# Fewer partial-sum rows in the routed FFN accumulation, with finer-grained ordering of list lengths, coefficients and gathered rows ahead of the node loop

A Trainium2 kernel in raw Bass, reviewed for correctness before it was run.

## The reference

~~~python
import numpy as np
import jax
import jax.numpy as jnp
def _softmax(x, axis=-1):
    return jax.nn.softmax(x, axis=axis)
def _gelu(x):
    return jax.nn.gelu(x, approximate=True)
def _silu(x):
    return jax.nn.silu(x)
def _sigmoid(x):
    return jax.nn.sigmoid(x)
def _layernorm(x, axis=-1, eps=1e-05):
    m = jnp.mean(x, axis=axis, keepdims=True)
    v = jnp.var(x, axis=axis, keepdims=True)
    return (x - m) / jnp.sqrt(v + eps)
def _scatter_add(tgt, idx, src, axis=0):
    return tgt.at[idx].add(src)
def _segment_sum(src, seg, n):
    return jax.ops.segment_sum(src, seg, n)
kernel_name = 'mk_adj_ffn_d1_adj_r2_9a0968'
def setup_inputs(seed: int=0):
    np.random.seed(seed)
    _w = jnp.asarray
    def _rec_inputs():
        import jax
        import jax.numpy as jnp
        _gk = jax.random.key(seed)
        x = -0.001547 + 1.001 * jax.random.normal(jax.random.fold_in(_gk, 1), (512, 128), jnp.float32)
        _w = (1.0 + jnp.arange(512, dtype=jnp.float32)) ** (-0.5)
        _w = _w / _w.mean()
        _pij = jnp.clip(0.03125 * _w[:, None] * _w[None, :], 0.0, 1.0)
        _a = jax.random.uniform(jax.random.fold_in(_gk, 2), (512, 512)) < _pij
        adj = _a.astype(jnp.int32)
        return (x, adj)
    x, adj = _rec_inputs()
    def _L0_gnn_setup():
        import jax, jax.numpy as jnp
        import numpy as np
        BT, BN, D, H = (512, 512, 128, 8)
        DH = D // H
        key = jax.random.key(seed)
        ks = jax.random.split(key, 16)
        s = 1.0 / np.sqrt(D)
        return {'h_target': jax.random.normal(ks[0], (BT, D), jnp.float32), 'h_neigh': jax.random.normal(ks[1], (BN, D), jnp.float32), 'adjacency': jax.random.randint(ks[2], (BT, BN), 0, 2, jnp.int32), 'edge_types': jax.random.randint(ks[3], (BT, BN), 0, 2, jnp.int32), 'Wq': jax.random.normal(ks[4], (D, D), jnp.float32) * s, 'bq': jnp.zeros((D,), jnp.float32), 'Wk': jax.random.normal(ks[5], (D, D), jnp.float32) * s, 'bk': jnp.zeros((D,), jnp.float32), 'Wv': jax.random.normal(ks[6], (D, D), jnp.float32) * s, 'bv': jnp.zeros((D,), jnp.float32), 'Wo': jax.random.normal(ks[7], (D, D), jnp.float32) * s, 'bo': jnp.zeros((D,), jnp.float32), 'E': jax.random.normal(ks[8], (2, D), jnp.float32)}
    _L0_gnn_all = _L0_gnn_setup()
    _L0_gnn_in = {k: v for k, v in _L0_gnn_all.items() if k in ('h_neigh', 'Wq', 'bq', 'Wk', 'bk', 'Wv', 'bv', 'Wo', 'bo', 'E')}
    del _L0_gnn_all
    def _L0_ffn_setup():
        import jax, jax.numpy as jnp
        import numpy as np
        INPUT_WIDTH = 128
        DEPTH = 7
        OUTPUT_WIDTH = 128
        N_NODES = 2 ** (DEPTH + 1) - 1
        key = jax.random.key(seed)
        k_x, k_w1, k_w2 = jax.random.split(key, 3)
        init1 = 1.0 / np.sqrt(INPUT_WIDTH)
        x = jax.random.normal(k_x, (2, 512, INPUT_WIDTH), dtype=jnp.float32)
        w1s = jax.random.uniform(k_w1, (N_NODES, INPUT_WIDTH), jnp.float32, -init1, init1)
        b1s = jnp.zeros((N_NODES,), jnp.float32)
        w2s = jax.random.uniform(k_w2, (N_NODES, INPUT_WIDTH, OUTPUT_WIDTH), jnp.float32, -init1, init1)
        b2s = jnp.zeros((N_NODES, OUTPUT_WIDTH), jnp.float32)
        return {'x': x, 'w1s': w1s, 'b1s': b1s, 'w2s': w2s, 'b2s': b2s}
    _L0_ffn_all = _L0_ffn_setup()
    _L0_ffn_in = {k: v for k, v in _L0_ffn_all.items() if k in ('w1s', 'b1s', 'w2s', 'b2s')}
    del _L0_ffn_all
    return {'x': x, 'adj': adj, 'L0_gnn_h_neigh': _L0_gnn_in['h_neigh'], 'L0_gnn_Wq': _L0_gnn_in['Wq'], 'L0_gnn_bq': _L0_gnn_in['bq'], 'L0_gnn_Wk': _L0_gnn_in['Wk'], 'L0_gnn_bk': _L0_gnn_in['bk'], 'L0_gnn_Wv': _L0_gnn_in['Wv'], 'L0_gnn_bv': _L0_gnn_in['bv'], 'L0_gnn_Wo': _L0_gnn_in['Wo'], 'L0_gnn_bo': _L0_gnn_in['bo'], 'L0_gnn_E': _L0_gnn_in['E'], 'L0_ffn_w1s': _L0_ffn_in['w1s'], 'L0_ffn_b1s': _L0_ffn_in['b1s'], 'L0_ffn_w2s': _L0_ffn_in['w2s'], 'L0_ffn_b2s': _L0_ffn_in['b2s']}
def reference(x, adj, L0_gnn_h_neigh, L0_gnn_Wq, L0_gnn_bq, L0_gnn_Wk, L0_gnn_bk, L0_gnn_Wv, L0_gnn_bv, L0_gnn_Wo, L0_gnn_bo, L0_gnn_E, L0_ffn_w1s, L0_ffn_b1s, L0_ffn_w2s, L0_ffn_b2s):
    import jax
    import jax.numpy as jnp
    def _L0_gnn_ref(h_target, h_neigh, adjacency, edge_types, Wq, bq, Wk, bk, Wv, bv, Wo, bo, E):
        import jax, jax.numpy as jnp
        import numpy as np
        BT, BN, D, H = (512, 512, 128, 8)
        DH = D // H
        Bt, d = h_target.shape
        Bn = h_neigh.shape[0]
        msg = h_neigh[None, :, :] + E[edge_types]
        q = (h_target @ Wq.T + bq).reshape(Bt, H, DH)
        k = (msg @ Wk.T + bk).reshape(Bt, Bn, H, DH)
        v = (msg @ Wv.T + bv).reshape(Bt, Bn, H, DH)
        scores = jnp.einsum('bhd,bnhd->bhn', q, k) / np.sqrt(DH).astype(np.float32)
        mask = adjacency[:, None, :] == 0
        scores = jnp.where(mask, jnp.float32(-1000000000.0), scores)
        attn = jax.nn.softmax(scores, axis=-1)
        attn = jnp.where(mask, jnp.float32(0.0), attn)
        out = jnp.einsum('bhn,bnhd->bhd', attn, v).reshape(Bt, d)
        return out @ Wo.T + bo
    def _L0_ffn_ref(x, w1s, b1s, w2s, b2s):
        import jax, jax.numpy as jnp
        import numpy as np
        INPUT_WIDTH = 128
        DEPTH = 7
        OUTPUT_WIDTH = 128
        N_NODES = 2 ** (DEPTH + 1) - 1
        B, S, D = x.shape
        flat_x = x.reshape(B * S, D)
        T = flat_x.shape[0]
        current = jnp.zeros((T,), dtype=jnp.int32)
        all_nodes = []
        all_logits = []
        for _ in range(DEPTH + 1):
            all_nodes.append(current)
            score = jnp.einsum('td,td->t', flat_x, w1s[current]) + b1s[current]
            all_logits.append(score)
            choice = ((jnp.sign(score) + 1.0) / 2.0).astype(jnp.int32)
            current = current * 2 + choice + 1
        logits = jnp.stack(all_logits, axis=1)
        path_weights = jax.nn.gelu(jnp.abs(logits), approximate=False)
        out = jnp.zeros((T, OUTPUT_WIDTH), dtype=x.dtype)
        for i in range(DEPTH + 1):
            nodes_i = all_nodes[i]
            t_i = jnp.einsum('td,tdo->to', flat_x, w2s[nodes_i]) + b2s[nodes_i]
            out = out + t_i * path_weights[:, i][:, None]
        return out.reshape(B, S, OUTPUT_WIDTH)
    x = x + _L0_gnn_ref(_layernorm(x, axis=-1), L0_gnn_h_neigh, adj, adj, L0_gnn_Wq, L0_gnn_bq, L0_gnn_Wk, L0_gnn_bk, L0_gnn_Wv, L0_gnn_bv, L0_gnn_Wo, L0_gnn_bo, L0_gnn_E)
    x = x + _L0_ffn_ref(_layernorm(x, axis=-1)[None], L0_ffn_w1s, L0_ffn_b1s, L0_ffn_w2s, L0_ffn_b2s)[0]
    return x
_drawn_inputs = setup_inputs
def setup_inputs(seed=0):
    import zlib
    import numpy as np
    out = dict(_drawn_inputs(seed))
    spreads = {'L0_gnn_bq': (0.0, 0.1),
     'L0_gnn_bk': (0.0, 0.1),
     'L0_gnn_bv': (0.0, 0.1),
     'L0_gnn_bo': (0.0, 0.1),
     'L0_ffn_b1s': (0.0, 0.1),
     'L0_ffn_b2s': (0.0, 0.1)}
    factors = {}
    for name, (base, spread) in spreads.items():
        noise = np.random.default_rng([zlib.crc32(name.encode()), seed]).standard_normal(out[name].shape)
        drawn = base * np.exp(spread * noise) if base else spread * noise
        out[name] = jnp.asarray(drawn.astype(out[name].dtype))
    for name, factor in factors.items():
        out[name] = (out[name] * factor).astype(out[name].dtype)
    return out
~~~

## The kernel before

This version passed the check below.

Parts that the change does not touch are left out, as marked.

~~~python
from contextlib import ExitStack
import concourse.bass as bass
from concourse import mybir
F32 = mybir.dt.float32
I32 = mybir.dt.int32
F16 = mybir.dt.float16
BF16 = mybir.dt.bfloat16
AX_X = mybir.AxisListType.X
ALU = mybir.AluOpType
ACT = mybir.ActivationFunctionType
P = 128
N_TOK = 512
N_NEIGH = 512
D = 128
HEADS = 8
DH = D // HEADS
TILES = N_TOK // P
NT = N_NEIGH // P
UNITS = TILES * HEADS
DEPTH = 7
LEVELS = DEPTH + 1
NODES = 2 ** LEVELS - 1
NODES_PAD = 2 ** LEVELS
LEAVES = 2 ** DEPTH
LEAF0 = LEAVES - 1
EPS = 1e-5
MASKED = 1e9
SCALE = float(DH) ** -0.5
RING = 4
W2_PARTS = 4
HALF = 4
STEP = 2 * HALF
DVE_BANKS = (0, 2, 3, 5, 7)
ACT_BANKS = (1, 4, 6)
DVE_SUMS = 3
POOL_SUMS = 2
SUMS = DVE_SUMS + POOL_SUMS
BIAS_BANK = 7
SUMMED_AFTER = ((), (0, 1), (2,), (3,))
STORED_AFTER = ((), (), (0, 1), (2, 3))
LAG = 2
QUAD = 4
SLOTS = 2 * QUAD
V_COLS = 32
TINY = 1e-30
LATE = (2, 6)
WARM_UP = 12
PARTS = 3
SIDE = 2
BANDS = 4
BAND = P // BANDS
PRODUCTS = ((0, 0), (0, 1), (1, 2))
SPLIT_AT = 3 * (NODES_PAD // W2_PARTS)
Q_SLICES = ((0, P), (P, N_TOK))
TILE_SLICES = tuple((lo // P, hi // P) for lo, hi in Q_SLICES)
GROUPS = ((0, 2), (2, 4))
WQ, WK, WV, WO = 0, SIDE, 2 * SIDE, 2 * SIDE + 1
BQ, BK, EDGE = 0, SIDE, 2 * SIDE
BIASES = 2 * D + NODES
BV, BO, B1 = 0, D, 2 * D
def entry_registers(engine, name):
    return [engine.alloc_register(f"{name}{i}") for i in range(STEP)]
def first_entries(engine, entry, nodes, s):
    engine.reg_load(entry[HALF:], nodes[0:1, s * NODES_PAD:s * NODES_PAD + HALF])
def entries_ahead(nc, engine, entry, nodes, at):
    at = nc.s_assert_within(at + HALF, HALF, TILES * NODES_PAD + HALF - STEP,
                            skip_runtime_bounds_check_because="at is a multiple of STEP inside the lists")
    engine.reg_load(entry, nodes[0:1, bass.ds(at, STEP)])
def node_at(engine, entry, j):
    return engine.snap(entry[(j + HALF) % STEP], min_val=0, max_val=NODES * D) // D
def list_entries(nc, engine, nodes, at):
    at = nc.s_assert_within(at, 0, TILES * NODES_PAD - STEP,
                            skip_runtime_bounds_check_because="at is a multiple of STEP inside the lists")
    _, found = nc.values_load_multi_w_load_instructions(
        nodes[0:1, bass.ds(at, STEP)], engines=(engine,), min_val=0, max_val=NODES * D,
        skip_runtime_bounds_check_because="entries are D times node numbers, D times NODES past the list's end")
    return found
def list_lengths(nc, engine, entries):
    _, lengths = nc.values_load_multi_w_load_instructions(
        entries[0:1, 0:TILES], engines=(engine,), min_val=STEP, max_val=NODES_PAD)
    return lengths
def tile_turns(eng, lengths, entry, nodes, turn, after):
    start = STEP
    for s in range(TILES):
        end = eng.snap(lengths[s] + start)
        if entry is not None:
            first_entries(eng, entry, nodes, s)
        with eng.Fori(start, end, STEP) as e:
            turn(s, e, e - start + s * NODES_PAD)
        after(s, end)
        start = end
def gnn_ffn_kernel(nc, x, adj, neigh_t, w_t, cols, rows, w1_t, w2_t, b2, x1_rows, out):
    with ExitStack() as ctx:
        def sb(name, shape, dt=F32):
            return ctx.enter_context(nc.sbuf_tensor(name, shape, dt))
        def ps(name):
            return ctx.enter_context(nc.psum_tensor(name, [P, 512], F32))
        def sem(name):
            return ctx.enter_context(nc.semaphore(name))
        def view(tensor, lo, size, dt, pattern, **dims):
            return tensor.rearrange("p a n -> p (a n)").bitcast(dt)[:, lo:lo + size].rearrange(pattern, **dims)
        w2 = sb("w2", [P, NODES_PAD, D])
        x_sb = sb("x_sb", [P, TILES, D])
        mask = sb("mask", [P, TILES, N_NEIGH], BF16)
# ... lines 105 to 112 left out
        row_sb = sb("row_sb", [P, BIASES])
        w1_sb = sb("w1_sb", [P, NODES])
        b2_sb = sb("b2_sb", [P, 2, D])
        ident = sb("ident", [P, P])
        ones_h = sb("ones_h", [P, P], F16)
        before = sb("before", [P, P], F16)
        count_row = sb("count_row", [P, N_TOK], F16)
        tile_row = sb("tile_row", [P, TILES + 1])
        node_col = sb("node_col", [P, 2], F16)
        token_col = sb("token_col", [P, TILES], F16)
        mhalf = sb("mhalf", [P, TILES])
        zero_col = sb("zero_col", [P, 1])
        stats = sb("stats", [P, TILES, 6])
        mv = sb("mv", [P, TILES, 2])
        veps = sb("veps", [P, TILES])
        rstd = sb("rstd", [P, TILES])
        row_room = sb("row_room", [P, 2 * TILES * D + HALF])
        row_pair = row_room[:, 0:2 * TILES * D].rearrange("p (i n) -> p i n", i=2)
        h_sb, o_sb = (row_pair[:, i, :].rearrange("p (t d) -> p t d", d=D) for i in range(2))
        h_t = sb("h_t", [P, N_TOK])
        early = sb("early", [P, SUMS + 1, TILES * D])
        v_st = sb("v_st", [P, NT, HEADS, V_COLS])
        prob = sb("prob", [P, RING, N_NEIGH])
        prob_t = sb("prob_t", [P, 2, N_NEIGH])
        negmax = sb("negmax", [P, TILES, HEADS])
        psums = sb("psums", [P, TILES, HEADS])
        o_t = sb("o_t", [P, N_TOK])
        x1 = sb("x1", [P, TILES, D])
        h_p = sb("h_p", [P, TILES, 2, D], F16)
        sides = sb("sides", [P, TILES, LEAVES, 2], F16)
        path = sb("path", [P, TILES, NODES_PAD], F16)
        path_s = sb("path_s", [P, TILES, NODES_PAD], F16)
        picked = sb("picked", [P, TILES, LEVELS])
        picked_p = sb("picked_p", [P, TILES, PARTS, LEVELS], BF16)
        weight_s = sb("weight_s", [P, TILES, LEVELS])
        leaf_count = sb("leaf_count", [P, P], F16)
        pos = sb("pos", [P, TILES])
        from_tile = sb("from_tile", [P, TILES, TILES + 1], F16)
        coef = sb("coef", [P, TILES, NODES_PAD])
        turned_up = sb("turned_up", [1, TILES], I32)
        scaled_sb = sb("scaled_sb", [P, len(ACT_BANKS), D])
        active_h = sb("active_h", [P, 2, TILES], F16)
        active = sb("active", [P, 2 * TILES])
        rank = sb("rank", [P, 2 * TILES])
        counts_sb = sb("counts_sb", [P, 2, TILES + 1])
        entries = sb("entries", [1, TILES], I32)
        token_s = sb("token_s", [P, TILES], I32)
        k_st = view(early[:], 0, 2 * SIDE * N_NEIGH, BF16, "p (i g n) -> p i g n", i=2, g=SIDE)
        q_st = view(early[:], 2 * SIDE * N_NEIGH, 3 * SIDE * N_TOK, BF16, "p (i g n) -> p i g n", i=3, g=SIDE)
        spare = w2[:, SPLIT_AT:, :]
        adj_sb = view(spare, 0, TILES * N_NEIGH, I32, "p (t n) -> p t n", n=N_NEIGH)
# ... lines 164 to 184 left out
        s_ps = ctx.enter_context(nc.psum_tensor("s_ps", [P, 4, 512], F32))
# ... lines 186 to 207 left out
        q_done, q_moved, q_first, q_second, q_mixed, q_third = (
            [sem(f"{what}{i}") for i in range(len(Q_SLICES))]
            for what in ("q_done", "q_moved", "q_first", "q_second", "q_mixed", "q_third"))
        scored, masked, exped, turned, summed = (
            sem("scored"), sem("masked"), sem("exped"), sem("turned"), sem("summed"))
        moved = [sem(f"moved{i}") for i in range(2)]
        o_out, o_back, o_scaled, o_moved = sem("o_out"), sem("o_back"), sem("o_scaled"), sem("o_moved")
        vstep = sem("vstep")
        o_turned, ot_ready, projected, x1_ready = (
            sem("o_turned"), sem("ot_ready"), sem("projected"), sem("x1_ready"))
        h_split, x1_out, node_scored, path_ready, leaves_counted, leaf_count_ready = (
            sem("h_split"), sem("x1_out"), sem("node_scored"), sem("path_ready"), sem("leaves_counted"),
            sem("leaf_count_ready"))
        placed, perm_ready, path_sorted, path_s_ready, h_sorted, hs_ready = (
            sem("placed"), sem("perm_ready"), sem("path_sorted"), sem("path_s_ready"), sem("h_sorted"),
            sem("hs_ready"))
        pos_ready, counts_moved, tokens_moved = sem("pos_ready"), sem("counts_moved"), sem("tokens_moved")
        tokens_sorted, counted, active_ready, ranked, chosen_ready, listed, lists_ready = (
            sem("tokens_sorted"), sem("counted"), sem("active_ready"), sem("ranked"), sem("chosen_ready"),
            sem("listed"), sem("lists_ready"))
        picked_ready, weighted, picked_split, weight_sorted, coef_ready, coef_turned, coef_t_ready = (
            sem("picked_ready"), sem("weighted"), sem("picked_split"), sem("weight_sorted"), sem("coef_ready"),
            sem("coef_turned"), sem("coef_t_ready"))
        x1_sorted, biased, bias_moved, acc_zero, zero_ready = (
            sem("x1_sorted"), sem("biased"), sem("bias_moved"), sem("acc_zero"), sem("zero_ready"))
        multiplied = [sem(f"multiplied{j}") for j in range(STEP)]
        added = [sem(f"added{i}") for i in range(len(DVE_BANKS))]
        scaled, pooled = ([sem(f"{what}{i}") for i in range(len(ACT_BANKS))] for what in ("scaled", "pooled"))
        tile_done, stored = sem("tile_done"), sem("stored")
        def emptied(j):
            return added[DVE_BANKS.index(j)] if j in DVE_BANKS else scaled[ACT_BANKS.index(j)]
        def moved_before(u):
            return (u + 1) // 2, u // 2
        block = ctx.enter_context(nc.Block())
        @block.sync
        def _(sp):
# ... lines 244 to 247 left out
            sp.dma_start(b2_sb[:, 0, :], b2[0:P, :]).then_inc(b2_in, 16)
            sp.dma_start(b2_sb[0:NODES - P, 1, :], b2[P:NODES, :]).then_inc(b2_in, 16)
            sp.wait_ge(adj_in, 16)
            sp.wait_ge(w1_in, 16)
            per = NODES_PAD // W2_PARTS
            for i in range(W2_PARTS):
                n0, n1 = i * per, min((i + 1) * per, NODES)
                if n0 == SPLIT_AT:
                    sp.wait_ge(summed, UNITS // QUAD)
# ... lines 257 to 259 left out
        def _(pool):
            nc.gpsimd.memset(ident[:], 0.0).then_inc(consts, 1)
            nc.gpsimd.memset(mhalf[:], -0.5).then_inc(consts, 1)
            pool.wait_ge(consts, 1)
            nc.gpsimd.affine_select(out=ident[:], in_=ident[:], compare_op=ALU.not_equal, fill=1.0,
                                    base=0, pattern=[[-1, P]], channel_multiplier=1).then_inc(consts, 1)
# ... lines 266 to 268 left out
            nc.gpsimd.memset(v_st[:], 0.0).then_inc(v_room, 1)
            pool.wait_ge(v_room, 1)
            nc.gpsimd.memset(v_st[:, :, :, DH:DH + 1], 1.0).then_inc(v_room, 1)
            pool.wait_ge(consts, 3)
            for i, (t0, t1) in enumerate(TILE_SLICES):
                pool.wait_ge(veps_ready, i + 1)
                nc.gpsimd.tensor_tensor(rstd[:, t0:t1], veps[:, t0:t1], mhalf[:, t0:t1], ALU.pow
                                        ).then_inc(rstd_ready, 1)
            pool.wait_ge(q_first[1], 1)
            nc.gpsimd.tensor_tensor(q_st[:, 1, :, P:], q_f[:, :, P:], q_st[:, 0, :, P:], ALU.subtract
                                    ).then_inc(q_second[1], 1)
            pool.wait_ge(row_in, 16)
            pool.wait_ge(h_ready, 2)
            nc.gpsimd.tensor_tensor(x_sb[:], x_sb[:], row_sb[:, BO:BO + D].unsqueeze(1).to_broadcast([P, TILES, D]),
                                    ALU.add).then_inc(x_biased, 1)
            nc.gpsimd.memset(ones_h[:], 1.0).then_inc(consts2, 1)
            nc.gpsimd.memset(w2[:, NODES:NODES_PAD, :], 0.0).then_inc(consts2, 1)
            nc.gpsimd.memset(path[:], 0.0).then_inc(consts2, 1)
            nc.gpsimd.memset(before[:], 1.0).then_inc(consts2, 1)
            pool.wait_ge(consts2, 4)
            nc.gpsimd.memset(path[:, :, 0:1], 1.0).then_inc(consts2, 1)
            nc.gpsimd.affine_select(out=before[:], in_=before[:], compare_op=ALU.is_gt, fill=0.0,
# ... lines 291 to 293 left out
            nc.gpsimd.iota(tile_row[:], [[P, TILES + 1]], base=0, channel_multiplier=0,
                           allow_small_or_imprecise_dtypes=True).then_inc(consts2, 1)
            nc.gpsimd.iota(node_col[:], [[P, 2]], base=-NODES, channel_multiplier=1,
                           allow_small_or_imprecise_dtypes=True).then_inc(consts2, 1)
            nc.gpsimd.iota(token_col[:], [[P, TILES]], base=0, channel_multiplier=1,
                           allow_small_or_imprecise_dtypes=True).then_inc(consts2, 1)
            for i, (t0, t1) in enumerate(GROUPS):
                pool.wait_ge(veps_ready, 3 + i)
                nc.gpsimd.tensor_tensor(rstd[:, t0:t1], veps[:, t0:t1], mhalf[:, t0:t1], ALU.pow
                                        ).then_inc(rstd_ready, 1)
            for i in range(len(ACT_BANKS)):
                pool.sem_inc(pooled[i], STEP)
            pool.wait_ge(x1_out, 16)
            pool.wait_ge(tokens_moved, 1)
            for t in range(TILES):
                nc.gpsimd.indirect_dma_start(out=acc[:, 0, t, :], out_offset=None, in_=x1_rows,
                                             in_offset=bass.IndirectOffsetOnAxis(ap=token_s[:, t:t + 1], axis=0)
                                             ).then_inc(x1_sorted, 16)
            pool.wait_ge(lists_ready, 2)
            pool.wait_ge(acc_zero, SUMS - 1)
            def add_scaled(s, e, at):
                for i in range(len(ACT_BANKS)):
                    pool.wait_ge(scaled[i], e + STEP)
                    if i + POOL_SUMS < len(ACT_BANKS):
                        pool.wait_ge(pooled[i + POOL_SUMS], e)
                    if i >= POOL_SUMS:
                        pool.wait_ge(pooled[i - POOL_SUMS], e + STEP)
                    mine = acc[:, DVE_SUMS + i % POOL_SUMS, s, :]
                    nc.gpsimd.tensor_tensor(mine, mine, scaled_sb[:, i, :], ALU.add).then_inc(pooled[i], STEP)
            def store(s, end):
                for tile in STORED_AFTER[s]:
                    pool.wait_ge(tile_done, tile + 1)
                    nc.gpsimd.indirect_dma_start(out=out, out_offset=bass.IndirectOffsetOnAxis(
                        ap=token_s[:, tile:tile + 1], axis=0), in_=result[:, tile, :], in_offset=None
                                                 ).then_inc(stored, 16)
            tile_turns(nc.gpsimd, list_lengths(nc, pool.engine, entries), None, nodes, add_scaled, store)
            pool.wait_ge(stored, 16 * TILES)
        @block.scalar
        def _(act):
            act.dma_start(col_sb[:], cols).then_inc(col_in, 16)
            act.dma_start(w_sb[:], w_t.rearrange("p (m o) -> p m o", o=D)).then_inc(w_in, 16)
            act.preload_act_table(ACT.Exp)
            act.dma_start(row_sb[:], rows.to_broadcast([P, BIASES])).then_inc(row_in, 16)
            act.dma_start(w1_sb[:], w1_t).then_inc(w1_in, 16)
            def keys(g):
# ... lines 339 to 343 left out
            def key_second(g):
                act.wait_ge(k_first[g], 2)
                nc.scalar.activation(k_1[:, g, :], k_r[:, g, :], ACT.Copy).then_inc(k_second[g], 1)
            def query(i, g, bank):
                lo, hi = Q_SLICES[i]
# ... lines 349 to 351 left out
            def query_first(i):
                lo, hi = Q_SLICES[i]
                act.wait_ge(q_moved[i], SIDE)
                nc.scalar.activation(q_st[:, 0, :, lo:hi], q_f[:, :, lo:hi], ACT.Copy).then_inc(q_first[i], 1)
            act.wait_ge(col_in, 16)
            keys(0)
# ... lines 358 to 367 left out
            for u in range(UNITS + LAG):
                v = u - LAG
                if v >= 0 and v % 2 == 0:
                    act.wait_ge(turned, v + 1)
                    if v >= SLOTS:
                        act.wait_ge(summed, (v - SLOTS) // QUAD + 1)
                    nc.scalar.activation(slots[v % SLOTS], turn_ps[0][:], ACT.Copy).then_inc(moved[0], 1)
                if u < UNITS:
                    t, h = divmod(u, HEADS)
# ... lines 377 to 388 left out
            values_out(TILES - 1)
            for i, (t0, t1) in enumerate(GROUPS):
                act.wait_ge(o_turned, i + 1)
                nc.scalar.activation(o_t[:, t0 * P:t1 * P], turn_ps[i][:, t0 * P:t1 * P], ACT.Copy
                                     ).then_inc(ot_ready, 1)
            act.wait_ge(x1_ready, len(GROUPS))
            act.dma_start(x1_rows.rearrange("(t p) d -> p t d", p=P), x1[:]).then_inc(x1_out, 16)
            for i, (t0, t1) in enumerate(GROUPS):
                act.wait_ge(h_turned, 3 + i)
                nc.scalar.activation(h_t[:, t0 * P:t1 * P], turn_ps[i][:, t0 * P:t1 * P], ACT.Copy
                                     ).then_inc(ht_ready, 1)
            act.preload_act_table(ACT.Gelu)
            act.wait_ge(zero_ready, 1)
            act.wait_ge(summed, UNITS // QUAD)
            for j in range(1, SUMS):
                nc.scalar.activation(acc[:, j], zero_col[:].unsqueeze(2).to_broadcast([P, TILES, D]), ACT.Copy
                                     ).then_inc(acc_zero, 1)
            act.wait_ge(picked_ready, 1)
            nc.scalar.activation(picked[:], picked[:], ACT.Abs).then_inc(weighted, 1)
            act.wait_ge(weighted, 1)
            nc.scalar.activation(picked[:], picked[:], ACT.Gelu).then_inc(weighted, 1)
            act.wait_ge(path_sorted, 1)
            nc.scalar.activation(path_s[:], s_ps[:, 2:4, :].rearrange("p b (s n) -> p (b s) n", n=NODES_PAD),
                                 ACT.Copy).then_inc(path_s_ready, 1)
            act.wait_ge(listed, 1)
            nc.scalar.activation(nodes[:, 0:TILES * NODES_PAD], s_ps[0:1, 0:2, :].rearrange("p a n -> p (a n)"), ACT.Copy,
                                 bias=float(NODES * D), scale=float(D)).then_inc(lists_ready, 1)
            act.wait_ge(h_sorted, 1)
            nc.scalar.activation(hs_t[:], turn_ps[1][:], ACT.Copy).then_inc(hs_ready, 1)
            act.wait_ge(lists_ready, 2)
            lengths = list_lengths(nc, act.engine, entries)
            for c in range(2):
                act.wait_ge(coef_turned, c + 1)
                nc.scalar.activation(coef_t[:, c, :], (turn_ps[1], misc_ps)[c][:], ACT.Copy
                                     ).then_inc(coef_t_ready, 1)
            for i in range(len(ACT_BANKS)):
                act.sem_inc(scaled[i], STEP)
            entry = entry_registers(nc.scalar, "entry_act")
            def scale(s, e, at):
                for i, j in enumerate(ACT_BANKS):
                    if i and ACT_BANKS[i - 1] < HALF <= j:
                        entries_ahead(nc, nc.scalar, entry, nodes, at)
                    act.wait_ge(multiplied[j], e)
                    act.wait_ge(pooled[i], e)
                    nc.scalar.activation(scaled_sb[:, i, :], product_ps[j], ACT.Copy,
                                         scale=coef[:, s, bass.ds(node_at(nc.scalar, entry, j), 1)]
                                         ).then_inc(scaled[i], STEP)
            def move_biases(s, end):
                if s < len(GROUPS):
                    t0, t1 = GROUPS[s]
                    act.wait_ge(biased, s + 1)
                    nc.scalar.activation(acc[:, SUMS, t0:t1], misc_ps[:, t0 * D:t1 * D].rearrange(
                        "p (t d) -> p t d", d=D), ACT.Copy).then_inc(bias_moved, 1)
            tile_turns(nc.scalar, lengths, entry, nodes, scale, move_biases)
        @block.tensor
        def _(pe):
# ... lines 445 to 474 left out
            def scores(pair):
# ... lines 476 to 492 left out
                for i, (k, q) in enumerate(PRODUCTS):
                    for u in units:
# ... lines 495 to 499 left out
                        if i == len(PRODUCTS) - 1:
                            ins.then_inc(scored, 1)
            def weighted_values(quad, m):
                t, g = divmod(quad, 2)
# ... lines 504 to 619 left out
            for s in range(TILES):
                last = by_order(turn_ps[0][:, s:s + 1], s, lambda t: [token_col[:, t:t + 1]])
            last.then_inc(tokens_sorted, 1)
            for s in range(TILES):
                last = by_order(s_ps[:, 2 + s // 2, (s % 2) * NODES_PAD:(s % 2 + 1) * NODES_PAD], s,
                                lambda t: [path[:, t, :]])
            last.then_inc(path_sorted, 1)
# ... lines 627 to 633 left out
            pe.wait_ge(picked_split, 2 * PARTS - 1)
            pe.wait_ge(counts_moved, 1)
            for s in range(TILES):
                last = by_order(aux_ps[:, s * PARTS * LEVELS:(s + 1) * PARTS * LEVELS], s,
                                lambda t: [picked_p[:, t].rearrange("p i l -> p (i l)")])
            last.then_inc(weight_sorted, 1)
            pe.wait_ge(h_split, 2)
            for t in range(TILES):
                for i in range(2):
                    last = nc.tensor.matmul(turn_ps[1][:], h_p[:, t, i, :], perm[:, t, :],
                                            start=(t == 0 and i == 0), stop=(t == TILES - 1 and i == 1))
            last.then_inc(h_sorted, 1)
            for i in range(W2_PARTS):
                pe.wait_ge(w2_in[i], 16)
            pe.wait_ge(b2_in, 32)
            pe.wait_ge(lists_ready, 2)
            lengths = list_lengths(nc, pe.engine, entries)
            pe.wait_ge(tokens_moved, 1)
            pe.wait_ge(hs_ready, 1)
            pe.wait_ge(coef_ready, 1)
            for c in range(2):
                transposes((turn_ps[1], misc_ps)[c], coef[:, :, c * P:(c + 1) * P], coef_turned)
            w2_flat = w2[:].rearrange("p n o -> p (n o)")
            def products(s, e, at):
                found = list_entries(nc, pe.engine, nodes, at)
                for j in range(STEP):
                    pe.wait_ge(emptied(j), e)
                    if s == 0 and j == HALF:
                        pe.wait_ge(coef_t_ready, 2)
                    if j == BIAS_BANK and 1 <= s <= len(GROUPS):
                        pe.wait_ge(bias_moved, s)
                    nc.tensor.matmul(product_ps[j], hs_t[:, s * P:(s + 1) * P],
                                     w2_flat[:, bass.ds(found[j], D)], start=True, stop=True
                                     ).then_inc(multiplied[j], STEP)
            def biases(s, end):
                if s < len(GROUPS):
                    pe.wait_ge(emptied(BIAS_BANK), end)
                    for tile in range(*GROUPS[s]):
                        for c in range(2):
                            last = nc.tensor.matmul(misc_ps[:, tile * D:(tile + 1) * D],
                                                    coef_t[:, c, tile * P:(tile + 1) * P], b2_sb[:, c, :],
                                                    start=(c == 0), stop=(c == 1))
                    last.then_inc(biased, 1)
            tile_turns(nc.tensor, lengths, None, nodes, products, biases)
        @block.vector
        def _(dve):
            steps = [0]
            def then(ins):
                steps[0] += 1
                ins.then_inc(vstep, 1)
                dve.wait_ge(vstep, steps[0])
            def statistics(src, t0=0, t1=TILES):
# ... lines 686 to 690 left out
                then(ins)
                nc.vector.tensor_scalar(veps[:, t0:t1], mv[:, t0:t1, 1], EPS, None, ALU.add).then_inc(veps_ready, 1)
            def normalise(src, nth, t0=0, t1=TILES):
                dve.wait_ge(rstd_ready, nth)
                for t in range(t0, t1):
                    ins = nc.vector.tensor_scalar(h_sb[:, t, :], src[:, t, :], mv[:, t, 0:1],
                                                  rstd[:, t:t + 1], ALU.subtract, ALU.mult)
                ins.then_inc(h_ready, 1)
            def split(src, parts, done, at=0):
                for i in range(len(parts)):
# ... lines 701 to 712 left out
            then(nc.vector.tensor_scalar(odd[:], lane[:], BAND // 2, None, ALU.bitwise_and))
            nc.vector.tensor_scalar(from_odd[:], odd[:], 0.0, -1.0, ALU.is_gt, ALU.mult).then_inc(sides_ready, 1)
            nc.vector.tensor_scalar(from_even[:], odd[:], 0.0, -1.0, ALU.is_equal, ALU.mult).then_inc(sides_ready, 1)
            for i in range(len(DVE_BANKS)):
                dve.sem_inc(added[i], STEP)
            dve.wait_ge(col_in, 16)
            nc.vector.tensor_scalar(bq_scaled[:], col_sb[:, BQ:BQ + SIDE], -SCALE, None, ALU.mult).then_inc(bq_ready, 1)
            dve.wait_ge(x_in, 16)
            for t0, t1 in TILE_SLICES:
                statistics(x_sb, t0, t1)
            dve.wait_ge(neigh_in, 16)
            nc.vector.tensor_scalar(msg[:], msg[:], col_sb[:, EDGE:EDGE + 1], None, ALU.add).then_inc(msg_ready, 1)
            def turn_back(i, bank):
                lo, hi = Q_SLICES[i]
# ... lines 727 to 765 left out
            nc.vector.tensor_tensor(v_st[:, :, :, 0:DH], score_ps[2].rearrange("p (m h c) -> p m h c", h=HEADS, c=DH),
                                    row_sb[:, BV:BV + D].rearrange("p (h c) -> p h c", c=DH).unsqueeze(1
                                    ).to_broadcast([P, NT, HEADS, DH]), ALU.add).then_inc(v_ready, 1)
            def normalise_values(t):
                dve.wait_ge(o_back, t + 1)
# ... lines 771 to 778 left out
            for u in range(UNITS + LAG):
# ... lines 780 to 803 left out
                if v >= 0 and v % 2 == 1:
                    dve.wait_ge(turned, v + 1)
                    if v >= SLOTS:
                        dve.wait_ge(summed, (v - SLOTS) // QUAD + 1)
                    nc.vector.tensor_copy(slots[v % SLOTS], turn_ps[1][:]).then_inc(moved[1], 1)
                if u >= 15 and (u - 15) % HEADS == 0:
                    normalise_values((u - 15) // HEADS)
# ... lines 811 to 836 left out
            for l in range(DEPTH):
# ... lines 838 to 841 left out
                if l < DEPTH - 1:
                    then(ins)
            ins.then_inc(path_ready, 1)
            dve.wait_ge(leaves_counted, 1)
            nc.vector.tensor_copy(leaf_count[:], aux_ps[:, 0:1].to_broadcast([P, P])).then_inc(leaf_count_ready, 1)
            then(nc.vector.tensor_tensor(scores_b[:, :, LEAF0:NODES], node_scores[:, :, LEAF0:NODES],
                                         b1[:, :, LEAF0:NODES].to_broadcast([P, TILES, LEAVES]), ALU.add))
# ... lines 849 to 858 left out
            for t in range(TILES):
                ins = nc.vector.tensor_scalar(perm[:, t, :], count_row[:], pos[:, t:t + 1], None, ALU.is_equal)
            ins.then_inc(perm_ready, 1)
            dve.wait_ge(counted, 1)
            counts = aux_ps[:, 0:2 * (TILES + 1)].rearrange("p (c t) -> p c t", c=2)
# ... lines 864 to 867 left out
            then(nc.vector.tensor_tensor(active[:].rearrange("p (c t) -> p c t", c=2), counts_sb[:, :, 0:TILES],
                                         counts_sb[:, :, 1:], ALU.is_gt))
            for l in range(LEVELS):
                ins = nc.vector.tensor_reduce(picked[:, :, l], prod[:, :, 2 ** l - 1:2 ** (l + 1) - 1], AX_X, ALU.add)
            ins.then_inc(picked_ready, 1)
            dve.wait_ge(tokens_sorted, 1)
            nc.vector.tensor_copy(token_s[:], turn_ps[0][:, 0:TILES]).then_inc(tokens_moved, 1)
            dve.wait_ge(ranked, 1)
            then(nc.vector.tensor_copy(rank[:], misc_ps[:, 0:2 * TILES]))
            for c in range(2):
                for s in range(TILES):
                    i = c * TILES + s
                    ins = nc.vector.tensor_scalar(chosen[:, c, s * NODES_PAD:(s + 1) * NODES_PAD],
                                                  count_row[:, 0:NODES_PAD], rank[:, i:i + 1],
                                                  active[:, i:i + 1], ALU.is_equal, ALU.mult)
            ins.then_inc(chosen_ready, 1)
            length = misc_ps[0:1, 2 * TILES:3 * TILES]
            then(nc.vector.tensor_scalar(turned_up[:], length, STEP - 1.0, None, ALU.add))
            nc.vector.tensor_scalar(entries[:], turned_up[:], -STEP, None, ALU.bitwise_and).then_inc(lists_ready, 1)
            dve.wait_ge(weighted, 2)
            split(picked[:], [picked_p[:, :, i, :] for i in range(PARTS)], picked_split)
            dve.wait_ge(weight_sorted, 1)
            parts = aux_ps[:, 0:TILES * PARTS * LEVELS].rearrange("p (s i l) -> p s l i", i=PARTS, l=LEVELS)
            then(nc.vector.tensor_reduce(weight_s[:], parts, AX_X, ALU.add))
            dve.wait_ge(path_s_ready, 1)
            for l in range(LEVELS):
                n = 2 ** l
                nc.vector.tensor_tensor(coef[:, :, n - 1:2 * n - 1], path_s[:, :, n - 1:2 * n - 1],
                                        weight_s[:, :, l:l + 1].to_broadcast([P, TILES, n]), ALU.mult)
            nc.vector.memset(coef[:, :, NODES:NODES_PAD], 0.0).then_inc(coef_ready, 1)
            dve.wait_ge(x1_sorted, 16 * TILES)
            dve.wait_ge(acc_zero, SUMS - 1)
            dve.wait_ge(lists_ready, 2)
            lengths = list_lengths(nc, dve.engine, entries)
            entry = entry_registers(nc.vector, "entry_dve")
            def add_up(s, e, at):
                for i, j in enumerate(DVE_BANKS):
                    if i and DVE_BANKS[i - 1] < HALF <= j:
                        entries_ahead(nc, nc.vector, entry, nodes, at)
                    dve.wait_ge(multiplied[j], e)
                    if i + DVE_SUMS < len(DVE_BANKS):
                        dve.wait_ge(added[i + DVE_SUMS], e)
                    if i >= DVE_SUMS:
                        dve.wait_ge(added[i - DVE_SUMS], e + STEP)
                    mine = acc[:, i % DVE_SUMS, s, :]
                    nc.vector.scalar_tensor_tensor(
                        out=mine, in0=product_ps[j], scalar=coef[:, s, bass.ds(node_at(nc.vector, entry, j), 1)],
                        in1=mine, op0=ALU.mult, op1=ALU.add).then_inc(added[i], STEP)
            def sum_up(s, end):
                if not SUMMED_AFTER[s]:
                    return
                for i in range(len(DVE_BANKS) - DVE_SUMS, len(DVE_BANKS)):
                    dve.wait_ge(added[i], end)
                for i in range(len(ACT_BANKS) - POOL_SUMS, len(ACT_BANKS)):
                    dve.wait_ge(pooled[i], end)
                dve.wait_ge(bias_moved, min(s, len(GROUPS)))
                for tile in SUMMED_AFTER[s]:
                    nc.vector.tensor_reduce(result[:, tile, :], acc[:, :, tile, :].rearrange("p j d -> p d j"),
                                            AX_X, ALU.add).then_inc(tile_done, 1)
            tile_turns(nc.vector, lengths, entry, nodes, add_up, sum_up)
_INS = ("x", "adj", "neigh_t", "w_t", "cols", "rows", "w1_t", "w2_t", "b2")
def kernel(**inputs):
    import numpy as np
    import concourse.bacc as bacc
    from concourse.bass_utils import run_bass_kernel_spmd as run
# ... lines 933 to 936 left out
    laid = {
# ... lines 938 to 941 left out
        "cols": np.stack([*bq, *bk, g["L0_gnn_E"][1], g["L0_gnn_E"][0]], axis=1),
        "rows": np.concatenate([g["L0_gnn_bv"], g["L0_gnn_bo"], g["L0_ffn_b1s"]])[None],
        "w1_t": g["L0_ffn_w1s"].T,
        "w2_t": g["L0_ffn_w2s"].transpose(1, 0, 2).reshape(D, NODES * D),
# ... lines 946 to 949 left out
    for name in _INS:
        a = np.ascontiguousarray(laid[name])
        arrays[f"in_{name}"] = a
        args.append(nc.dram_tensor(f"in_{name}", a.shape, mybir.dt.from_np(a.dtype), kind="ExternalInput").ap())
    args.append(nc.dram_tensor("x1_rows", (N_TOK, D), F32, kind="Internal").ap())
    args.append(nc.dram_tensor("out_x", (N_TOK, D), F32, kind="ExternalOutput").ap())
# ... lines 956 to 959 left out
~~~

## The change

The change cuts the accumulator from five partial sums to three (two on the vector engine, one on Pool), so the final reduction reads fewer rows and less zeroing is needed. It also shortens the lead-in to the node loop. List lengths get their own semaphore, and the coefficients are produced and transposed leaf half first, into a PSUM bank that does not wait for the sorted activations. The vector engine starts each token tile once that tile's gathered residual rows have arrived, instead of waiting for all four gathers.

~~~diff
--- before.py
+++ after.py
@@ -31,12 +31,14 @@
 HALF = 4
 STEP = 2 * HALF
 DVE_BANKS = (0, 2, 3, 5, 7)
 ACT_BANKS = (1, 4, 6)
-DVE_SUMS = 3
-POOL_SUMS = 2
+DVE_SUMS = 2
+POOL_SUMS = 1
 SUMS = DVE_SUMS + POOL_SUMS
+EARLY_ROWS = 5
 BIAS_BANK = 7
+COEF_CHUNKS = (1, 0)
 SUMMED_AFTER = ((), (0, 1), (2,), (3,))
 STORED_AFTER = ((), (), (0, 1), (2, 3))
 LAG = 2
 QUAD = 4
@@ -74,8 +76,10 @@
     _, found = nc.values_load_multi_w_load_instructions(
         nodes[0:1, bass.ds(at, STEP)], engines=(engine,), min_val=0, max_val=NODES * D,
         skip_runtime_bounds_check_because="entries are D times node numbers, D times NODES past the list's end")
     return found
+def last_of(i, sums, banks):
+    return i + sums * ((len(banks) - 1 - i) // sums)
 def list_lengths(nc, engine, entries):
     _, lengths = nc.values_load_multi_w_load_instructions(
         entries[0:1, 0:TILES], engines=(engine,), min_val=STEP, max_val=NODES_PAD)
     return lengths
@@ -129,9 +133,9 @@
         row_room = sb("row_room", [P, 2 * TILES * D + HALF])
         row_pair = row_room[:, 0:2 * TILES * D].rearrange("p (i n) -> p i n", i=2)
         h_sb, o_sb = (row_pair[:, i, :].rearrange("p (t d) -> p t d", d=D) for i in range(2))
         h_t = sb("h_t", [P, N_TOK])
-        early = sb("early", [P, SUMS + 1, TILES * D])
+        early = sb("early", [P, EARLY_ROWS, TILES * D])
         v_st = sb("v_st", [P, NT, HEADS, V_COLS])
         prob = sb("prob", [P, RING, N_NEIGH])
         prob_t = sb("prob_t", [P, 2, N_NEIGH])
         negmax = sb("negmax", [P, TILES, HEADS])
@@ -224,8 +228,9 @@
         pos_ready, counts_moved, tokens_moved = sem("pos_ready"), sem("counts_moved"), sem("tokens_moved")
         tokens_sorted, counted, active_ready, ranked, chosen_ready, listed, lists_ready = (
             sem("tokens_sorted"), sem("counted"), sem("active_ready"), sem("ranked"), sem("chosen_ready"),
             sem("listed"), sem("lists_ready"))
+        lengths_ready = sem("lengths_ready")
         picked_ready, weighted, picked_split, weight_sorted, coef_ready, coef_turned, coef_t_ready = (
             sem("picked_ready"), sem("weighted"), sem("picked_split"), sem("weight_sorted"), sem("coef_ready"),
             sem("coef_turned"), sem("coef_t_ready"))
         x1_sorted, biased, bias_moved, acc_zero, zero_ready = (
@@ -308,15 +313,15 @@
             for t in range(TILES):
                 nc.gpsimd.indirect_dma_start(out=acc[:, 0, t, :], out_offset=None, in_=x1_rows,
                                              in_offset=bass.IndirectOffsetOnAxis(ap=token_s[:, t:t + 1], axis=0)
                                              ).then_inc(x1_sorted, 16)
-            pool.wait_ge(lists_ready, 2)
+            pool.wait_ge(lengths_ready, 1)
             pool.wait_ge(acc_zero, SUMS - 1)
             def add_scaled(s, e, at):
                 for i in range(len(ACT_BANKS)):
                     pool.wait_ge(scaled[i], e + STEP)
-                    if i + POOL_SUMS < len(ACT_BANKS):
-                        pool.wait_ge(pooled[i + POOL_SUMS], e)
+                    if i < POOL_SUMS:
+                        pool.wait_ge(pooled[last_of(i, POOL_SUMS, ACT_BANKS)], e)
                     if i >= POOL_SUMS:
                         pool.wait_ge(pooled[i - POOL_SUMS], e + STEP)
                     mine = acc[:, DVE_SUMS + i % POOL_SUMS, s, :]
                     nc.gpsimd.tensor_tensor(mine, mine, scaled_sb[:, i, :], ALU.add).then_inc(pooled[i], STEP)
@@ -412,16 +417,17 @@
                                  ACT.Copy).then_inc(path_s_ready, 1)
             act.wait_ge(listed, 1)
             nc.scalar.activation(nodes[:, 0:TILES * NODES_PAD], s_ps[0:1, 0:2, :].rearrange("p a n -> p (a n)"), ACT.Copy,
                                  bias=float(NODES * D), scale=float(D)).then_inc(lists_ready, 1)
+            act.wait_ge(lengths_ready, 1)
+            lengths = list_lengths(nc, act.engine, entries)
             act.wait_ge(h_sorted, 1)
             nc.scalar.activation(hs_t[:], turn_ps[1][:], ACT.Copy).then_inc(hs_ready, 1)
-            act.wait_ge(lists_ready, 2)
-            lengths = list_lengths(nc, act.engine, entries)
-            for c in range(2):
-                act.wait_ge(coef_turned, c + 1)
-                nc.scalar.activation(coef_t[:, c, :], (turn_ps[1], misc_ps)[c][:], ACT.Copy
+            for i, c in enumerate(COEF_CHUNKS):
+                act.wait_ge(coef_turned, i + 1)
+                nc.scalar.activation(coef_t[:, c, :], (turn_ps[0], misc_ps)[c][:], ACT.Copy
                                      ).then_inc(coef_t_ready, 1)
+            act.wait_ge(lists_ready, 1)
             for i in range(len(ACT_BANKS)):
                 act.sem_inc(scaled[i], STEP)
             entry = entry_registers(nc.scalar, "entry_act")
             def scale(s, e, at):
@@ -645,15 +651,16 @@
             last.then_inc(h_sorted, 1)
             for i in range(W2_PARTS):
                 pe.wait_ge(w2_in[i], 16)
             pe.wait_ge(b2_in, 32)
-            pe.wait_ge(lists_ready, 2)
+            pe.wait_ge(lengths_ready, 1)
             lengths = list_lengths(nc, pe.engine, entries)
             pe.wait_ge(tokens_moved, 1)
+            for i, c in enumerate(COEF_CHUNKS):
+                pe.wait_ge(coef_ready, i + 1)
+                transposes((turn_ps[0], misc_ps)[c], coef[:, :, c * P:(c + 1) * P], coef_turned)
+            pe.wait_ge(lists_ready, 1)
             pe.wait_ge(hs_ready, 1)
-            pe.wait_ge(coef_ready, 1)
-            for c in range(2):
-                transposes((turn_ps[1], misc_ps)[c], coef[:, :, c * P:(c + 1) * P], coef_turned)
             w2_flat = w2[:].rearrange("p n o -> p (n o)")
             def products(s, e, at):
                 found = list_entries(nc, pe.engine, nodes, at)
                 for j in range(STEP):
@@ -882,39 +889,47 @@
                                                   active[:, i:i + 1], ALU.is_equal, ALU.mult)
             ins.then_inc(chosen_ready, 1)
             length = misc_ps[0:1, 2 * TILES:3 * TILES]
             then(nc.vector.tensor_scalar(turned_up[:], length, STEP - 1.0, None, ALU.add))
-            nc.vector.tensor_scalar(entries[:], turned_up[:], -STEP, None, ALU.bitwise_and).then_inc(lists_ready, 1)
+            nc.vector.tensor_scalar(entries[:], turned_up[:], -STEP, None, ALU.bitwise_and).then_inc(lengths_ready, 1)
             dve.wait_ge(weighted, 2)
             split(picked[:], [picked_p[:, :, i, :] for i in range(PARTS)], picked_split)
+            dve.wait_ge(lengths_ready, 1)
+            lengths = list_lengths(nc, dve.engine, entries)
             dve.wait_ge(weight_sorted, 1)
             parts = aux_ps[:, 0:TILES * PARTS * LEVELS].rearrange("p (s i l) -> p s l i", i=PARTS, l=LEVELS)
             then(nc.vector.tensor_reduce(weight_s[:], parts, AX_X, ALU.add))
             dve.wait_ge(path_s_ready, 1)
-            for l in range(LEVELS):
+            def coefficients(l):
                 n = 2 ** l
-                nc.vector.tensor_tensor(coef[:, :, n - 1:2 * n - 1], path_s[:, :, n - 1:2 * n - 1],
-                                        weight_s[:, :, l:l + 1].to_broadcast([P, TILES, n]), ALU.mult)
-            nc.vector.memset(coef[:, :, NODES:NODES_PAD], 0.0).then_inc(coef_ready, 1)
-            dve.wait_ge(x1_sorted, 16 * TILES)
+                return nc.vector.tensor_tensor(coef[:, :, n - 1:2 * n - 1], path_s[:, :, n - 1:2 * n - 1],
+                                               weight_s[:, :, l:l + 1].to_broadcast([P, TILES, n]), ALU.mult)
+            nc.vector.memset(coef[:, :, NODES:NODES_PAD], 0.0)
+            coefficients(DEPTH).then_inc(coef_ready, 1)
+            for l in range(DEPTH):
+                ins = coefficients(l)
+            ins.then_inc(coef_ready, 1)
+            dve.wait_ge(coef_ready, 2)
+            dve.wait_ge(lists_ready, 1)
             dve.wait_ge(acc_zero, SUMS - 1)
-            dve.wait_ge(lists_ready, 2)
-            lengths = list_lengths(nc, dve.engine, entries)
+            dve.wait_ge(x1_sorted, 16)
             entry = entry_registers(nc.vector, "entry_dve")
             def add_up(s, e, at):
                 for i, j in enumerate(DVE_BANKS):
                     if i and DVE_BANKS[i - 1] < HALF <= j:
                         entries_ahead(nc, nc.vector, entry, nodes, at)
                     dve.wait_ge(multiplied[j], e)
-                    if i + DVE_SUMS < len(DVE_BANKS):
-                        dve.wait_ge(added[i + DVE_SUMS], e)
+                    if i < DVE_SUMS:
+                        dve.wait_ge(added[last_of(i, DVE_SUMS, DVE_BANKS)], e)
                     if i >= DVE_SUMS:
                         dve.wait_ge(added[i - DVE_SUMS], e + STEP)
                     mine = acc[:, i % DVE_SUMS, s, :]
                     nc.vector.scalar_tensor_tensor(
                         out=mine, in0=product_ps[j], scalar=coef[:, s, bass.ds(node_at(nc.vector, entry, j), 1)],
                         in1=mine, op0=ALU.mult, op1=ALU.add).then_inc(added[i], STEP)
             def sum_up(s, end):
+                if s + 1 < TILES:
+                    dve.wait_ge(x1_sorted, 16 * (s + 2))
                 if not SUMMED_AFTER[s]:
                     return
                 for i in range(len(DVE_BANKS) - DVE_SUMS, len(DVE_BANKS)):
                     dve.wait_ge(added[i], end)
~~~

## The check

The check is the build for the chip, then a run in the instruction-level simulator with its race detector on. The run must end, and the outputs must be finite and agree with the reference within bounds. The ways it can end:

A. it passes
B. a data race: two accesses to the same memory (SBUF, PSUM or DRAM) that nothing orders, a PSUM bank conflict among them
C. a semaphore race: a wait that different increments can meet, or an increment or clear that is not ordered with a wait and can change what the wait sees
D. deadlock or hang: instructions wait on each other for ever, whether the build finds the cycle, the simulator stops, or the run times out
E. NaN or inf turns up in an output or on the way
F. wrong values: finite, but they differ from the reference by more than the check allows
G. a read of memory that was never written or still holds another tile's data, or an access out of bounds
H. the build refuses the kernel: no space, an operand or instruction that the hardware rules do not allow, or a check of the builder such as low-precision accumulation
I. the chip stops the program with an error

## The review, before the run

**Gathered rows, `x1_sorted` (least trusted).** Pool issues four indirect DMAs back to back into `acc[:, 0, t, :]`. Each ends in `.then_inc(x1_sorted, 16)`, and Pool waits for nothing between them.

The old reader waited for `16 * TILES` = 64, the sum of every increment, so completion order did not matter. The new reader waits for 16 before tile 0, then `16 * (s + 2)` = 32, 48 and 64 after tiles 0, 1 and 2. The totals fit, so nothing hangs.

The values 16, 32 and 48 do not name a particular DMA, however. The Trainium skill ("DMA: Bandwidth & Descriptors") says one DMA's sixteen completions come from engines that finish independently. It also says that two DMAs in flight on one semaphore can fill each other's count. Sixteen can be, for example, 12 from gather 0 and 4 from gather 1. The first `scalar_tensor_tensor` on `acc[:, 0, 0, :]` could then read rows that have not landed, and the gather could later overwrite the sum.

Sharing a queue does not make the first sixteen increments those of gather 0, and no other wait on the vector engine covers the gathers. The other DMA semaphores visible here are waited at their full total (`b2_in` at 32, `stored` at 64) or belong to one transfer (`w2_in[i]`). These are the only partial waits on a shared one. A race detector should object even if all four gathers land early in the simulated run.

**Accumulator rows.** `k_st` takes 2048 bf16 and `q_st` 3072, together 2560 fp32 or exactly five rows of 512, so `EARLY_ROWS = 5` fits. The used rows are 0 and 1 (vector), 2 (Pool) and 3 (bias). The definition of `acc` is not shown. If it spans all of `early` instead of `SUMS + 1` rows, `acc[:, :, tile, :]` also sums row 4, which still holds the third part of `q_st`. That would give finite wrong values and is the second risk.

**Vector chain.** `last_of(0, 2, DVE_BANKS)` = 4 and `last_of(1, 2, DVE_BANKS)` = 3. The orders are 0→2→4→next 0 and 1→3→next 1. Waits at `e` and `e + STEP` match the initial `sem_inc` of 8 plus 8 per trip. `sum_up` waits on indices 3 and 4, the ends of both chains. Safe.

**Pool chain.** `last_of(0, 1, ACT_BANKS)` = 2, so the order is 0→1→2→next 0, and `sum_up` waits on `pooled[2]`. Safe.

**Zeroing.** `range(1, SUMS)` gives two increments and the waits ask for `SUMS - 1` = 2. ACT zeroes only after all of `summed`, so the scores have finished with `early`. Safe.

**Lengths and lists.** `lengths_ready` has one increment (vector) and `lists_ready` one (ACT). Every reader of `entries` waits on the first. PE, ACT and the vector engine wait on the second before reading `nodes`, and Pool does not read `nodes`. Safe.

**Coefficients.** Level 7 writes columns 127 to 254 and the memset writes 255, so chunk 1 (128 to 255) is complete at `coef_ready` 1. Chunk 0 is complete at 2. The writes are disjoint and from one engine. ACT pairs `coef_turned` 1 with chunk 1 and 2 with chunk 0. Safe.

**PSUM reuse.** `turn_ps[0]` last held the sorted tokens, and PE waits for `tokens_moved`. `misc_ps` is free after `lengths_ready`, since both of its reads precede it. `turn_ps[1]` is guarded by `hs_ready` before `products`. The path banks are covered through `coef_ready`, and the upper product banks by `coef_t_ready` at 2. Safe, assuming the hidden product bank order puts `turn_ps[0]` at index 4 or above, as the old guard suggests.

**Deadlock.** PE issues the sorted activations before it waits on coefficients, ACT moves them before the coefficients, and the vector engine's lengths load waits only on its own increment. No cycle found.

**Numerics.** Only the fp32 summation order changes.

Chances: A 23%, B 9%, C 50%, D 2%, E 1%, F 12%, G 1%, H 1%, I 1%.

Forecast: C

## The result

The version failed with a semaphore race.

~~~text
SemaphoreRace: DVE (I-2211) waits for semaphore $197 x1_sorted >= 16, which can be met by Pool (I-111) (incremented it to 16) and also by Pool (I-120) (incremented it to 64): on hardware the wait may pass after either.
~~~

## The repair

A later version passed the same check. Against the failing version:

~~~diff
--- before.py
+++ after.py
@@ -227,20 +227,21 @@
             sem("hs_ready"))
         pos_ready, counts_moved, tokens_moved = sem("pos_ready"), sem("counts_moved"), sem("tokens_moved")
         tokens_sorted, counted, active_ready, ranked, chosen_ready, listed, lists_ready = (
             sem("tokens_sorted"), sem("counted"), sem("active_ready"), sem("ranked"), sem("chosen_ready"),
             sem("listed"), sem("lists_ready"))
         lengths_ready = sem("lengths_ready")
         picked_ready, weighted, picked_split, weight_sorted, coef_ready, coef_turned, coef_t_ready = (
             sem("picked_ready"), sem("weighted"), sem("picked_split"), sem("weight_sorted"), sem("coef_ready"),
             sem("coef_turned"), sem("coef_t_ready"))
-        x1_sorted, biased, bias_moved, acc_zero, zero_ready = (
-            sem("x1_sorted"), sem("biased"), sem("bias_moved"), sem("acc_zero"), sem("zero_ready"))
+        x1_sorted = [sem(f"x1_sorted{t}") for t in range(TILES)]
+        biased, bias_moved, acc_zero, zero_ready = (
+            sem("biased"), sem("bias_moved"), sem("acc_zero"), sem("zero_ready"))
         multiplied = [sem(f"multiplied{j}") for j in range(STEP)]
         added = [sem(f"added{i}") for i in range(len(DVE_BANKS))]
         scaled, pooled = ([sem(f"{what}{i}") for i in range(len(ACT_BANKS))] for what in ("scaled", "pooled"))
         tile_done, stored = sem("tile_done"), sem("stored")
         def emptied(j):
             return added[DVE_BANKS.index(j)] if j in DVE_BANKS else scaled[ACT_BANKS.index(j)]
         def moved_before(u):
             return (u + 1) // 2, u // 2
         block = ctx.enter_context(nc.Block())
@@ -307,19 +308,19 @@
                 nc.gpsimd.tensor_tensor(rstd[:, t0:t1], veps[:, t0:t1], mhalf[:, t0:t1], ALU.pow
                                         ).then_inc(rstd_ready, 1)
             for i in range(len(ACT_BANKS)):
                 pool.sem_inc(pooled[i], STEP)
             pool.wait_ge(x1_out, 16)
             pool.wait_ge(tokens_moved, 1)
             for t in range(TILES):
                 nc.gpsimd.indirect_dma_start(out=acc[:, 0, t, :], out_offset=None, in_=x1_rows,
                                              in_offset=bass.IndirectOffsetOnAxis(ap=token_s[:, t:t + 1], axis=0)
-                                             ).then_inc(x1_sorted, 16)
+                                             ).then_inc(x1_sorted[t], 16)
             pool.wait_ge(lengths_ready, 1)
             pool.wait_ge(acc_zero, SUMS - 1)
             def add_scaled(s, e, at):
                 for i in range(len(ACT_BANKS)):
                     pool.wait_ge(scaled[i], e + STEP)
                     if i < POOL_SUMS:
                         pool.wait_ge(pooled[last_of(i, POOL_SUMS, ACT_BANKS)], e)
                     if i >= POOL_SUMS:
                         pool.wait_ge(pooled[i - POOL_SUMS], e + STEP)
@@ -905,36 +906,36 @@
                                                weight_s[:, :, l:l + 1].to_broadcast([P, TILES, n]), ALU.mult)
             nc.vector.memset(coef[:, :, NODES:NODES_PAD], 0.0)
             coefficients(DEPTH).then_inc(coef_ready, 1)
             for l in range(DEPTH):
                 ins = coefficients(l)
             ins.then_inc(coef_ready, 1)
             dve.wait_ge(coef_ready, 2)
             dve.wait_ge(lists_ready, 1)
             dve.wait_ge(acc_zero, SUMS - 1)
-            dve.wait_ge(x1_sorted, 16)
+            dve.wait_ge(x1_sorted[0], 16)
             entry = entry_registers(nc.vector, "entry_dve")
             def add_up(s, e, at):
                 for i, j in enumerate(DVE_BANKS):
                     if i and DVE_BANKS[i - 1] < HALF <= j:
                         entries_ahead(nc, nc.vector, entry, nodes, at)
                     dve.wait_ge(multiplied[j], e)
                     if i < DVE_SUMS:
                         dve.wait_ge(added[last_of(i, DVE_SUMS, DVE_BANKS)], e)
                     if i >= DVE_SUMS:
                         dve.wait_ge(added[i - DVE_SUMS], e + STEP)
                     mine = acc[:, i % DVE_SUMS, s, :]
                     nc.vector.scalar_tensor_tensor(
                         out=mine, in0=product_ps[j], scalar=coef[:, s, bass.ds(node_at(nc.vector, entry, j), 1)],
                         in1=mine, op0=ALU.mult, op1=ALU.add).then_inc(added[i], STEP)
             def sum_up(s, end):
                 if s + 1 < TILES:
-                    dve.wait_ge(x1_sorted, 16 * (s + 2))
+                    dve.wait_ge(x1_sorted[s + 1], 16)
                 if not SUMMED_AFTER[s]:
                     return
                 for i in range(len(DVE_BANKS) - DVE_SUMS, len(DVE_BANKS)):
                     dve.wait_ge(added[i], end)
                 for i in range(len(ACT_BANKS) - POOL_SUMS, len(ACT_BANKS)):
                     dve.wait_ge(pooled[i], end)
                 dve.wait_ge(bias_moved, min(s, len(GROUPS)))
                 for tile in SUMMED_AFTER[s]:
                     nc.vector.tensor_reduce(result[:, tile, :], acc[:, :, tile, :].rearrange("p j d -> p d j"),
~~~

## Why

**The fault.** Pool issues four gathers in a row, one per token tile. Each writes `acc[:, 0, t, :]` and ends in `.then_inc(x1_sorted, 16)`. Pool waits for nothing between them, so all four can be in flight on one semaphore.

Before the change the vector engine had a single wait, `dve.wait_ge(x1_sorted, 16 * TILES)`, which is 64. That is the sum of all four increments. It can be met only when every gather has finished, in whatever order they finish.

The change split this into `dve.wait_ge(x1_sorted, 16)` ahead of the node loops and `dve.wait_ge(x1_sorted, 16 * (s + 2))` in `sum_up`. The `sum_up` wait runs after tiles 0, 1 and 2 and asks for 32, 48 and 64. The totals are right, so no wait is unreachable.

The values 16, 32 and 48 do not identify a transfer. "16" was meant to say that the gather for tile 0 has landed, but it only says that sixteen increments have arrived from any of the four.

**The message.** The tool reports the wait `x1_sorted >= 16` on DVE. In the simulated run, I-111 took the semaphore to 16 and I-120 took it to 64. 64 is the fourth increment of 16, so these are two different gathers.

For this wait the detector takes neither gather's increment as ordered after the other's. It therefore reports that I-120's increment could meet the same wait. If the wait passes on a mix of increments, some of them from another tile's gather, `scalar_tensor_tensor` can read and write `acc[:, 0, 0, :]` while tile 0's gather is still outstanding.

**The repair.** `x1_sorted` becomes a list, `[sem(f"x1_sorted{t}") for t in range(TILES)]`. Three lines follow from it:
- each gather increments `x1_sorted[t]`;
- the wait before the loops becomes `dve.wait_ge(x1_sorted[0], 16)`;
- the wait in `sum_up` becomes `dve.wait_ge(x1_sorted[s + 1], 16)`.

Each semaphore now receives exactly one transfer's 16, so a wait for 16 can be met by that transfer alone. This cures the fault: the vector engine starts tile `s + 1` only after that tile's own gather has finished. The early start on tile 0 is kept. The separate line that declares `biased`, `bias_moved`, `acc_zero` and `zero_ready` only rewrites the old tuple without `x1_sorted`.

Nothing else differs in the repaired version, and it passed. The three accumulator rows, the new `added` and `pooled` chains, `lengths_ready`, and the coefficient order with its PSUM banks therefore had no part in this failure.

Going back to one wait for `16 * TILES` before the loops should also remove the message, at the cost of the overlap (not run in this version).

**Not settled.** The run stopped on the semaphore check, so it does not show the output values. The tool names only the wait for 16. The waits for 32 and 48 have the same defect by the same reasoning, but no message shows them. The wait for 64 is the full total and is sound.

## On a chip

It could do harm: the Trainium skill ("DMA: Bandwidth & Descriptors") says that two DMAs in flight on one semaphore can fill each other's count, and reports stale partitions seen on trn2 in one test program. Here the vector engine could sum onto rows that have not landed, and the gather could then overwrite that sum. This kernel was not run on a chip, and how often the four gathers would finish late enough is not shown.

## The review in hindsight

The review forecast C and named the line. The deciding step was to ask what each wait value proves and not only whether the totals fit: "The values 16, 32 and 48 do not name a particular DMA, however." It set this against the old wait for 64, where completion order could not matter. It then checked that no other wait on the vector engine covered the gathers.

It also kept the semaphore question apart from the data outcome. It expected the detector to object "even if all four gathers land early in the simulated run", and it put C ahead of B and F.

Its second worry, that `acc` might span five rows and sum stale data, is closed by the repaired version. That version leaves the row layout alone and passed.

## What to carry to other kernels

When one wait for the total of several DMAs is split into waits for partial counts, check whether the DMAs share a semaphore and can be in flight together. A partial count says how many increments have arrived, not which transfer they came from, and issue order on one queue does not settle it. Give each in-flight transfer its own semaphore if a consumer has to start on one of them, or keep waiting for the full total.
